# A change to a kernel

A Trainium2 kernel in raw Bass. Each change is traced through the code before it is run; then its result is given, and at the end why.

## The inputs

From the reference program:

~~~python
kernel_name = 'mk_seq_preln_d1_jaxref_r4_9ed6d1'
_drawn_inputs = setup_inputs
def setup_inputs(seed: int=0):
    np.random.seed(seed)
    _w = jnp.asarray
    def _L0_attn_setup():
        import jax, jax.numpy as jnp
        import numpy as np
        DIM = 256
        HEADS = 16
        DIM_HEAD = 64
        DIM_INNER = HEADS * DIM_HEAD
        def rms_norm(x, gamma):
            eps = 1e-12
            norm = jnp.maximum(jnp.linalg.norm(x, axis=-1, keepdims=True), eps)
            return x / norm * x.shape[-1] ** 0.5 * (gamma + 1.0)
        key = jax.random.key(seed)
        k1, k2, k3 = jax.random.split(key, 3)
        x = jax.random.normal(k1, (2, 512, DIM), dtype=jnp.float32)
        gamma = jnp.zeros((DIM,), dtype=jnp.float32)
        w_qkv = jax.random.normal(k2, (DIM, DIM_INNER * 3), dtype=jnp.float32) * DIM ** (-0.5)
        w_out = jax.random.normal(k3, (DIM_INNER, DIM), dtype=jnp.float32) * DIM_INNER ** (-0.5)
        return {'x': x, 'gamma': gamma, 'w_qkv': w_qkv, 'w_out': w_out}
    _L0_attn_in = _L0_attn_setup()
    def _L0_ffn_setup():
        import jax, jax.numpy as jnp
        import numpy as np
        NUM_EXPERTS = 8
        TOP_K = 2
        key = jax.random.key(seed)
        ks = jax.random.split(key, 4)
        B, S, H, F = (4, 1024, 256, 1024)
        x = jax.random.normal(ks[0], (B, S, H), dtype=jnp.float32)
        router_w = jax.random.normal(ks[1], (H, NUM_EXPERTS), dtype=jnp.float32) * 0.02
        w1 = jax.random.normal(ks[2], (H, F), dtype=jnp.float32) * 0.02
        b1 = jnp.zeros((F,), dtype=jnp.float32)
        w2 = jax.random.normal(ks[3], (F, H), dtype=jnp.float32) * 0.02
        b2 = jnp.zeros((H,), dtype=jnp.float32)
        return {'x': x, 'router_w': router_w, 'w1': w1, 'b1': b1, 'w2': w2, 'b2': b2}
    _L0_ffn_in = _L0_ffn_setup()
    _d = {'L0_attn_x': _L0_attn_in['x'], 'L0_attn_gamma': _L0_attn_in['gamma'], 'L0_attn_w_qkv': _L0_attn_in['w_qkv'], 'L0_attn_w_out': _L0_attn_in['w_out'], 'L0_ffn_router_w': _L0_ffn_in['router_w'], 'L0_ffn_w1': _L0_ffn_in['w1'], 'L0_ffn_b1': _L0_ffn_in['b1'], 'L0_ffn_w2': _L0_ffn_in['w2'], 'L0_ffn_b2': _L0_ffn_in['b2']}
    _x0 = _d['L0_attn_x']
    _d['L0_attn_x'] = jax.random.normal(jax.random.fold_in(jax.random.key(seed), 1), (8, 512, 256), dtype=_x0.dtype)
    del _x0
    return _d
def setup_inputs(seed=0):
    import zlib
    import numpy as np
    out = dict(_drawn_inputs(seed))
    spreads = {'L0_attn_gamma': (0.0, 0.416), 'L0_ffn_b1': (0.0, 0.1), 'L0_ffn_b2': (0.0, 0.1)}
    factors = {'L0_ffn_router_w': 8.0}
    for name, (base, spread) in spreads.items():
        noise = np.random.default_rng([zlib.crc32(name.encode()), seed]).standard_normal(out[name].shape)
        drawn = base * np.exp(spread * noise) if base else spread * noise
        out[name] = jnp.asarray(drawn.astype(out[name].dtype))
    for name, factor in factors.items():
        out[name] = (out[name] * factor).astype(out[name].dtype)
    return out
~~~

## The kernel

This version passes the check below.

~~~python
from contextlib import ExitStack
import concourse.bass as bass
from concourse import mybir
F32 = mybir.dt.float32
F32R = mybir.dt.float32r
ALU = mybir.AluOpType
ACT = mybir.ActivationFunctionType
AX = mybir.AxisListType
P = 128
B, SEQ, D = 8, 512, 256
HEADS, DH = 16, 64
INNER = HEADS * DH
FF = 1024
EXPERTS = 8
TT = SEQ // P
KT = D // P
FT = FF // P
PAIRS = HEADS // 2
NPAIR = B * PAIRS
NHEAD = B * HEADS
NUNIT = 2 * NHEAD
SPB = 2 * HEADS
LN_EPS = 1e-5
RMS_EPS = 1e-12
SCALE = DH ** -0.5
LN_SLOT = 13
FIRST_STEP = -10
LAST_STEP = NUNIT // 2 + 1
STEPS = NUNIT // 2
SPB_STEPS = SPB // 2
FIRST_SLOT = LN_SLOT - SPB
LAST_SLOT = NUNIT + 3
UP_SLOT = NUNIT
TAIL_UPS = 4
WARM = 26
PS_SCORE = (0, 2)
PS_PT_ODD = 4
PS_PT_EVEN = 6
PS_OUT = 5
PS_AUX = {1: 4, 2: 6, 3: 7}
PS_UP = (0, 1)
PS_XT = 2
PS_ROUTER = 4
PS_DOWN = (5, 6)
PS_LAST_OUT = (7, 6, 5, 4)
def plan_aux():
    plan, index, place_of = {}, {}, []
    for step in range(FIRST_STEP, LAST_STEP + 1):
        b, rel = divmod(step, SPB_STEPS)
        blocks = []
        if step == -4:
            blocks += [(1, "xt", 0, 0), (2, "xt", 0, 1)]
        if step == -3:
            blocks += [(1, "q", 0), (2, "k", 0)]
        if step == 0:
            blocks.append((3, "v", 0, 0))
        if step % 2 == 0 and step // 2 + 1 in range(1, NPAIR):
            blocks += [(1, "q", step // 2 + 1), (2, "k", step // 2 + 1)]
        if step % 4 == 3 and (step + 1) // 4 in range(1, NPAIR // 2):
            blocks.append((1, "v", (step + 1) // 4, 0))
        if step % 4 == 1 and step // 4 in range(NPAIR // 2):
            blocks.append((1, "v", step // 4, 1))
        if rel == 13 and 0 <= b < B:
            blocks += [(2, "xt", b + 1, 0), (3, "xt", b + 1, 1)]
        for half in range(2 * B - 1):
            since = step - (8 * half + 11)
            places = {0: 2, 2: 2, 4: 2, 6: 2} if half % 2 else {0: 2, 3: 3, 4: 2, 6: 2}
            if since in places:
                blocks.append((places[since], "out", half, list(places).index(since)))
        for place, *task in sorted(blocks):
            index[tuple(task)] = len(index)
            place_of.append(place)
            plan.setdefault(step, []).append((index[tuple(task)], place, *task))
    last_out = []
    for tile in range(TT):
        task = ("out", 2 * B - 1, tile)
        index[task] = len(index)
        last_out.append((index[task], 0, *task))
    return plan, index, place_of, last_out
def layer_kernel(nc, x, gamma_cols, w_qkv, w_out, router_w, w1, b1_cols, w2, b2_rows, ident, out):
    aux_at, aux_index, aux_place, last_out = plan_aux()
    x_v = x.rearrange("b (p t) d -> b p t d", t=TT)
    out_v = out.rearrange("b (p t) d -> b p t d", t=TT)
    x1_dram = nc.dram_tensor("x1_scratch", (B, P, TT, D), F32, kind="Internal").ap()
    wqkv_v = w_qkv.rearrange("(k p) n -> p k n", p=P)
    wout_v = w_out.rearrange("(k p) n -> p k n", p=P)
    w1_v = w1.rearrange("(k p) n -> p k n", p=P)
    w2_v = w2.rearrange("(k p) n -> p k n", p=P)
    rw_v = router_w.rearrange("(k p) e -> p k e", p=P)
    with ExitStack() as ctx:
        def sb(name, shape, dt, scope=ctx):
            return scope.enter_context(nc.sbuf_tensor(name, shape, dt))
        def sem(name):
            return ctx.enter_context(nc.semaphore(name))
        ps = ctx.enter_context(nc.psum_tensor("ps", [P, 8, 512], F32))
        wbig = [sb("wbig_hi", [P, KT * 3 * INNER], F32R), sb("wbig_lo", [P, KT * 3 * INNER], F32R)]
        wqkv = [w[:, :].rearrange("p (k n) -> p k n", k=KT) for w in wbig]
        w1s = [w[:, 0:KT * FF].rearrange("p (k n) -> p k n", k=KT) for w in wbig]
        w2s = [w[:, KT * FF:KT * FF + FT * D].rearrange("p (k n) -> p k n", k=FT) for w in wbig]
        identity = sb("identity", [P, P], F32)
        gain = sb("gain", [P, KT], F32)
        gamma_sb = sb("gamma_sb", [P, KT], F32)
        b1_sb = sb("b1_sb", [P, FT], F32)
        rw_sb = sb("rw_sb", [P, KT, EXPERTS], F32)
        rw_parts = sb("rw_parts", [P, KT, 2 * EXPERTS], F32R)
        halves = sb("halves", [P, 2, TT], F32)
        ln_stats = sb("ln_stats", [P, TT, 6], F32)
        ln_mv = sb("ln_mv", [P, TT, 2], F32)
        ln_var = sb("ln_var", [P, 2, TT], F32)
        ln_pow = sb("ln_pow", [P, 2, TT], F32)
        ln_std, ln_rstd = ln_pow[:, 0, :], ln_pow[:, 1, :]
        ln_norm = sb("ln_norm", [P, 3, TT], F32)
        ln_scale = sb("ln_scale", [P, TT], F32)
        wstage = sb("wstage", [P, 1024], F32)
        xin = sb("xin", [P, TT, D], F32)
        xres = sb("xres", [P, TT, D], F32)
        xn = sb("xn", [P, TT, D], F32)
        xT = [sb("xT_hi", [P, KT, SEQ], F32R), sb("xT_lo", [P, KT, SEQ], F32R)]
        QL, QH, KH, KL = range(4)
        nat = sb("nat", [P, 2, 4, SEQ], F32R)
        NPROB = 3
        prob = sb("prob", [P, NPROB, 1024], F32)
        pT = [sb("pT_hi", [P, 2, 2 * TT, 2 * P], F32R), sb("pT_lo", [P, 2, 2 * TT, 2 * P], F32R)]
        att = ctx.enter_context(ExitStack())
        vbuf = sb("vbuf", [P, 2, TT, 4, 2 * DH], F32R, att)
        wout = [sb("wout_hi", [P, PAIRS, D], F32R, att), sb("wout_lo", [P, PAIRS, D], F32R, att)]
        halves_out = sb("halves_out", [P, 2, 2, SEQ], F32, att)
        att_hi_v = sb("att_hi_v", [P, SEQ], F32, att)
        att_lo_v = sb("att_lo_v", [P, SEQ], F32, att)
        NATT = 7
        attT = [sb("attT_hi", [P, NATT, SEQ], F32R, att), sb("attT_lo", [P, NATT, SEQ], F32R, att)]
        negmax = sb("negmax", [P, 4, 2], F32, att)
        rowsum = sb("rowsum", [P, 4, 2], F32, att)
        rowinv = sb("rowinv", [P, 4, 2], F32, att)
        att.close()
        f_x1 = [xin[:, :, :], prob[:, 0, :].rearrange("p (t d) -> p t d", t=TT), xres[:, :, :]]
        f_x2 = xn
        f_xT = [(xT[0], nat[:, 0, 0:2]), (xT[1], nat[:, 0, 2:4])]
        f_h = [prob[:, 1, 0:SEQ], prob[:, 1, SEQ:2 * SEQ], prob[:, 2, 0:SEQ]]
        f_hT = [p[:, :, :, :].rearrange("p a k q -> p (a k q)").rearrange("p (f q) -> p f q", f=FT) for p in pT]
        ffn = ctx.enter_context(ExitStack())
        b2_sb = sb("b2_sb", [P, D], F32, ffn)
        f_y = sb("f_y", [P, 2, 2, D], F32, ffn)
        f_o = sb("f_o", [P, 2, TT, D], F32, ffn)
        r_logitT = sb("r_logitT", [2 * EXPERTS, SEQ], F32, ffn)
        r_half = sb("r_half", [P, TT, EXPERTS], F32, ffn)
        r_logit = sb("r_logit", [P, TT, EXPERTS], F32, ffn)
        r_max = sb("r_max", [P, TT], F32, ffn)
        r_shift = sb("r_shift", [P, TT, EXPERTS], F32, ffn)
        r_exp = sb("r_exp", [P, TT, EXPERTS], F32, ffn)
        r_sum = sb("r_sum", [P, TT], F32, ffn)
        r_inv = sb("r_inv", [P, TT], F32, ffn)
        r_prob = sb("r_prob", [P, TT, EXPERTS], F32, ffn)
        r_top = sb("r_top", [P, TT, 8], F32, ffn)
        r_tsum = sb("r_tsum", [P, TT], F32, ffn)
        r_tinv = sb("r_tinv", [P, TT], F32, ffn)
        r_pair = sb("r_pair", [P, TT, 2], F32, ffn)
        r_weight = sb("r_weight", [P, 2, TT], F32, ffn)
        ffn.close()
        s_const = sem("const_loaded")
        s_router = sem("router_weights_loaded")
        s_b2 = sem("b2_loaded")
        s_x = sem("x_loaded")
        s_xres = sem("residual_loaded")
        s_wload = [sem(f"weights_loaded{i}") for i in range(4)]
        s_warm = sem("warm_operand_set")
        s_whi = sem("weights_hi")
        s_wlo = sem("weights_lo")
        s_wlo_pool = sem("weights_lo_pool")
        s_half = sem("exponents_set")
        s_dve = sem("dve_step")
        s_var = sem("variance_ready")
        s_pow = sem("powers_ready")
        s_xn = sem("xn_ready")
        s_score = sem("scores_done")
        s_max = sem("rowmax_done")
        s_exp = sem("exp_done")
        s_inv = sem("rowinv_done")
        s_prob = sem("probabilities_normalised")
        s_pt = sem("probabilities_transposed")
        s_pthi = sem("pT_hi_done")
        s_ptlo = sem("pT_lo_done")
        s_pv = sem("pv_done")
        s_halves = sem("halves_out_copied")
        s_merge = sem("halves_regrouped")
        s_head = sem("pair_output_added")
        s_atthi = sem("attT_hi_done")
        s_att = sem("attT_done")
        s_auxfull = sem("aux_block_in_psum")
        s_auxhi = sem("aux_hi_done")
        s_aux = sem("aux_block_done")
        s_x1 = sem("x1_stored")
        s_fx1 = [sem(f"f_x1_loaded{i}") for i in range(3)]
        s_fx2 = sem("f_x2_ready")
        s_fxt = sem("f_x2_transposed")
        s_fxthi = sem("f_xT_hi")
        s_fxtlo = sem("f_xT_lo")
        s_frm = sem("router_product")
        s_flt = sem("router_product_copied")
        s_frt = sem("router_logits")
        s_frs = sem("router_shifted")
        s_fre = sem("router_exp")
        s_up = sem("up_done")
        s_gelu = sem("gelu_done")
        s_hhi = sem("hidden_hi")
        s_hlo = sem("hidden_lo")
        s_down = sem("down_done")
        s_fy = sem("down_read")
        s_fo = sem("ffn_out_ready")
        s_out = [sem(f"out_stored{i}") for i in range(2)]
        block = ctx.enter_context(nc.Block())
        def aux_bank(block_no):
            last = block_no - last_out[0][0]
            if last >= 0:
                return PS_LAST_OUT[last]
            return PS_AUX[aux_place[block_no]]
        N_CONST = 2
        N_CHUNKS = 12
        def weight_chunk(i):
            if i < 6:
                cols, k = i // 2, i % 2
                c = slice(cols * INNER, (cols + 1) * INNER)
                return wqkv_v[:, k, c], [w[:, k, c] for w in wqkv]
            if i < 8:
                c = slice((i - 6) * 4, (i - 6) * 4 + 4)
                return wout_v[:, c, :], [w[:, c, :].rearrange("p k n -> p (k n)") for w in wout]
            if i < 10:
                return w1_v[:, i - 8, :], [w[:, i - 8, :] for w in w1s]
            c = slice((i - 10) * 4, (i - 10) * 4 + 4)
            return w2_v[:, c, :], [w[:, c, :].rearrange("p k n -> p (k n)") for w in w2s]
        stage_of = [0, 1, 2, 3, 0, 1] + [3] * (N_CHUNKS - 6)
        nth_in_stage = [stage_of[:i].count(stage_of[i]) for i in range(N_CHUNKS)]
        POOL_CHUNKS = (2, 3, 6, 7, 8, 9, 10, 11)
        slot_of_chunks = {FIRST_SLOT + 4: [0], FIRST_SLOT + 9: [1], -9: [2, 3], -6: [4], -4: [5], 6: [6], 10: [7]}
        slot_of_chunks.update({NUNIT - 6: [8], NUNIT - 4: [9], NUNIT - 2: [10], NUNIT + 2: [11]})
        HIDDEN_SLOTS = [UP_SLOT + 2, UP_SLOT + 3]
        def weight_stage(i):
            return prob[:, stage_of[i], :] if stage_of[i] < NPROB else wstage[:, :]
        def wait_weight_loaded(eng, i):
            eng.wait_ge(s_wload[stage_of[i]], 16 * (nth_in_stage[i] + 1))
        def wait_weight_split(eng, i):
            if i in POOL_CHUNKS:
                eng.wait_ge(s_wlo_pool, POOL_CHUNKS.index(i) + 1)
            else:
                eng.wait_ge(s_wlo, i + 1 - sum(j < i for j in POOL_CHUNKS))
        def load_weight(sp, i):
            if nth_in_stage[i]:
                wait_weight_split(sp, max(j for j in range(i) if stage_of[j] == stage_of[i]))
            sp.dma_start(weight_stage(i), weight_chunk(i)[0]).then_inc(s_wload[stage_of[i]], 16)
        def weight_slots(slot):
            return slot_of_chunks.get(slot, [])
        def ln_task(slot):
            b, step = divmod(slot - LN_SLOT, SPB)
            return (b + 1, step) if step < 9 and 0 <= b + 1 <= B else None
        def aux_of(step):
            blocks = aux_at.get(step, [])
            return [block for block in blocks if block[1] == 1], [block for block in blocks if block[1] > 1]
        def odd_tiles(n):
            t, u = divmod(n, 2)
            return [[p[:, t % 2, :, u * P + r * DH:u * P + (r + 1) * DH] for p in pT] for r in range(2)]
        def even_tile(n):
            t, u = divmod(n, 2)
            return [p[:, t % 2, :, u * P:(u + 1) * P].rearrange("p a (r q) -> p a r q", r=2) for p in pT]
        def v_slots(quad, t):
            return vbuf[:, quad % 2, t].rearrange("p (g h) (x d) -> p g (h x) d", g=2, x=2)
        def bank_blocks(bank):
            return ps[:, bank, :].rearrange("p (a q) -> p a q", a=2 * TT)
        def two_bank_blocks(bank):
            return ps[:, bank:bank + 2, :].rearrange("p r (a q) -> p a r q", a=2 * TT)
        @block.sync
        def _(sp):
            sp.dma_start(xin[:, :, :], x_v[0]).then_inc(s_x, 16)
            load_weight(sp, 0)
            sp.dma_start(identity[:, :], ident).then_inc(s_const, 16)
            sp.dma_start(gamma_sb[:, :], gamma_cols).then_inc(s_const, 16)
            for i in range(1, 7):
                load_weight(sp, i)
            sp.dma_start(b1_sb[:, :], b1_cols).then_inc(s_router, 16)
            for k in range(KT):
                sp.dma_start(rw_sb[:, k, :], rw_v[:, k, :]).then_inc(s_router, 16)
            def regroup(pair):
                src = halves_out[:, pair % 2]
                sp.wait_ge(s_halves, 2 * pair + 2)
                if pair >= 1:
                    sp.wait_ge(s_att, pair)
                sp.dma_start(att_hi_v[0:DH, :], src[0:DH, 0, :]).then_inc(s_merge, 16)
                sp.dma_start(att_hi_v[DH:P, :], src[DH:P, 1, :]).then_inc(s_merge, 16)
                sp.dma_start(att_lo_v[0:DH, :], src[DH:P, 0, :]).then_inc(s_merge, 16)
                sp.dma_start(att_lo_v[DH:P, :], src[0:DH, 1, :]).then_inc(s_merge, 16)
            for slot in range(FIRST_SLOT, LAST_SLOT + 1):
                b, rel = divmod(slot, SPB)
                if rel == 24 and b + 2 < B:
                    sp.wait_ge(s_xn, b + 2)
                    sp.dma_start(xin[:, :, :], x_v[b + 2]).then_inc(s_x, 16)
                if rel == 24 and b + 2 == B:
                    sp.wait_ge(s_xn, B)
                    sp.wait_ge(s_x1, 16)
                    sp.dma_start(f_x1[0], x1_dram[0]).then_inc(s_fx1[0], 16)
                pair = (slot - 7) // 4
                if rel % 4 == 3 and 0 <= pair < NPAIR:
                    regroup(pair)
                if rel == 19 and 1 <= b < B:
                    sp.wait_ge(s_aux, aux_index[("out", 2 * b - 1, TT - 1)] + 1)
                    sp.dma_start(x1_dram[b - 1], xres[:, :, :]).then_inc(s_x1, 16)
                if rel == 20 and 0 <= b < B:
                    if b >= 1:
                        sp.wait_ge(s_x1, 16 * b)
                    sp.dma_start(xres[:, :, :], x_v[b]).then_inc(s_xres, 16)
                for i in weight_slots(slot - 1):
                    if 6 < i + 1 < N_CHUNKS:
                        load_weight(sp, i + 1)
            def load_x1(c):
                sp.dma_start(f_x1[c % 3], x1_dram[c]).then_inc(s_fx1[c % 3], 16)
            def store_out(c, part):
                sp.wait_ge(s_fo, 2 * c + part + 1)
                sp.dma_start(out_v[c][:, 2 * part:2 * part + 2], f_o[:, c % 2, 2 * part:2 * part + 2])\
                    .then_inc(s_out[c % 2], 16)
            sp.wait_ge(s_pt, 2 * NUNIT)
            load_x1(1)
            sp.wait_ge(s_pv, STEPS)
            sp.dma_start(b2_sb[:, :], b2_rows).then_inc(s_b2, 16)
            sp.wait_ge(s_aux, aux_index[("out", 2 * B - 1, TT - 1)] + 1)
            sp.dma_start(x1_dram[B - 1], xres[:, :, :]).then_inc(s_x1, 16)
            sp.wait_ge(s_x1, 16 * B)
            load_x1(2)
            for c in range(B):
                store_out(c, 0)
                store_out(c, 1)
                if c + 3 < B:
                    load_x1(c + 3)
            for i in range(2):
                sp.wait_ge(s_out[i], 32 * (B // 2))
        @block.tensor
        def _(pe):
            def products(dst, stationary, moving, first, last):
                terms = [(0, 0), (1, 0), (0, 1)]
                for n, (i, j) in enumerate(terms):
                    ins = pe.matmul(dst, stationary[i], moving[j], start=first and n == 0,
                                    stop=last and n == len(terms) - 1)
                return ins
            def scores(n):
                pair, tile = divmod(n, TT)
                if tile == 0:
                    pe.wait_ge(s_aux, aux_index[("k", pair)] + 1)
                if n >= 2:
                    pe.wait_ge(s_exp, 2 * (n - 2) + 2)
                q0 = tile * P
                part = nat[:, pair % 2]
                for q_part, k_part in ((QH, KH), (QL, KH)):
                    for h in range(2):
                        rows = slice(h * DH, (h + 1) * DH)
                        pe.matmul(ps[:, PS_SCORE[n % 2] + h, :], part[rows, q_part, q0:q0 + P], part[rows, k_part, :],
                                  start=q_part == QH, stop=False)
                for h in range(2):
                    rows = slice(h * DH, (h + 1) * DH)
                    pe.matmul(ps[:, PS_SCORE[n % 2] + h, :], part[rows, QH, q0:q0 + P], part[rows, KL, :],
                              start=False, stop=True).then_inc(s_score, 1)
            def transpose_prob(n):
                pe.wait_ge(s_prob, 2 * n + 2)
                bank = PS_PT_ODD if n % 2 else PS_PT_EVEN
                step = (n + 3) // 2 if n % 2 else (n + 2) // 2
                before_first, before_rest = aux_of(step - 1)
                if n % 2:
                    if before_first:
                        pe.wait_ge(s_aux, before_first[-1][0] + 1)
                    elif n >= 2:
                        pe.wait_ge(s_ptlo, 2 * (n - 2) + 2)
                    if step >= 3:
                        pe.wait_ge(s_halves, step - 2)
                else:
                    if before_rest:
                        pe.wait_ge(s_aux, before_rest[-1][0] + 1)
                    if n >= 2:
                        pe.wait_ge(s_ptlo, 2 * (n - 2) + 2)
                for a in range(2 * TT):
                    for r in range(2):
                        rows = slice(r * DH, (r + 1) * DH)
                        ins = pe.transpose(ps[:, bank + r, a * DH:(a + 1) * DH],
                                           prob[rows, n % NPROB, a * P:(a + 1) * P], identity[rows, rows])
                        if a == 2 * TT - 1:
                            ins.then_inc(s_pt, 1)
            def weighted_values(t):
                pair = t // 2
                quad = pair // 2
                pe.wait_ge(s_ptlo, 4 * t + 4)
                pe.wait_ge(s_aux, aux_index[("v", quad, 1)] + 1)
                for h in range(2):
                    for part in range(2):
                        for k in range(TT):
                            ins = pe.matmul(ps[:, PS_OUT, h * 2 * P:(h + 1) * 2 * P],
                                            vbuf[:, quad % 2, k, pair % 2 * 2 + h, :],
                                            pT[part][:, t % 2, h * TT + k, :], start=part == 0 and k == 0,
                                            stop=part == 1 and k == TT - 1)
                ins.then_inc(s_pv, 1)
            def aux(step, block_no, place, kind, *args):
                tile = 2 * step - 3 if place == 1 else 2 * step - 2
                same_bank = [j + 1 for j in range(block_no) if aux_bank(j) == aux_bank(block_no)]
                if place and 0 <= tile < NUNIT:
                    pe.wait_ge(s_ptlo, 2 * tile + (1 if place == 1 else 2))
                elif same_bank:
                    pe.wait_ge(s_aux, same_bank[-1])
                if kind in "qk" and args[0] == 0:
                    pe.wait_ge(s_aux, aux_index[("xt", 0, KT - 1)] + 1)
                elif kind in "qkv" and block_no >= 4:
                    pe.wait_ge(s_aux, max(j for (name, *_), j in aux_index.items() if name == "xt" and j < block_no) + 1)
                bank = ps[:, aux_bank(block_no), :]
                if kind == "xt":
                    b, k = args
                    if b < B:
                        pe.wait_ge(s_xn, b + 1)
                    else:
                        pe.wait_ge(s_fx2, 1)
                    if b == 0:
                        pe.wait_ge(s_const, 16 * N_CONST)
                    for t in range(TT):
                        ins = pe.transpose(bank[:, t * P:(t + 1) * P], xn[:, t, k * P:(k + 1) * P],
                                           identity[:, :])
                elif kind in "qk":
                    pair, = args
                    base = (kind == "k") * INNER + pair % PAIRS * P
                    wait_weight_split(pe, 1 if kind == "q" else 3)
                    if kind == "k":
                        pe.wait_ge(s_whi, 4)
                    for k in range(KT):
                        ins = products(bank, [w[:, k, base:base + P] for w in wqkv],
                                       [v[:, k, :] for v in xT], k == 0, k == KT - 1)
                elif kind == "v":
                    quad, part = args
                    base = 2 * INNER + quad % (PAIRS // 2) * 4 * DH
                    wait_weight_split(pe, 5)
                    for t in range(2):
                        c = (2 * part + t) * P
                        for k in range(KT):
                            ins = products(bank[:, t * D:(t + 1) * D], [v[:, k, c:c + P] for v in xT],
                                           [w[:, k, base:base + 4 * DH] for w in wqkv], k == 0, k == KT - 1)
                elif kind == "out":
                    half, tile = args
                    wait_weight_split(pe, 7)
                    for j in range(4):
                        pair = 4 * half + j
                        if tile == 0:
                            pe.wait_ge(s_att, pair + 1)
                        ins = products(bank[:, 0:D],
                                       [a[:, pair % NATT, tile * P:(tile + 1) * P] for a in attT],
                                       [w[:, pair % PAIRS, :] for w in wout], j == 0, j == 3)
                ins.then_inc(s_auxfull, 1)
            def wait_x2_split(c):
                if c == 0:
                    pe.wait_ge(s_aux, aux_index[("xt", B, KT - 1)] + 1)
                else:
                    pe.wait_ge(s_fxtlo, c)
            def transpose_x2(c):
                pe.wait_ge(s_fx2, c + 1)
                if c >= 2:
                    pe.wait_ge(s_fxtlo, c - 1)
                for k in range(KT):
                    for t in range(TT):
                        ins = pe.transpose(ps[:, PS_XT + k, t * P:(t + 1) * P],
                                           f_x2[:, t, k * P:(k + 1) * P], identity[:, :])
                ins.then_inc(s_fxt, 1)
            def route(c):
                wait_x2_split(c)
                if c >= 1:
                    pe.wait_ge(s_frs, c)
                for k in range(KT):
                    for part in range(2):
                        ins = pe.matmul(ps[0:2 * EXPERTS, PS_ROUTER, :], rw_parts[:, k, :],
                                        f_xT[part][c % 2][:, k, :], start=k == 0 and part == 0,
                                        stop=k == KT - 1 and part == 1)
                ins.then_inc(s_frm, 1)
            def transpose_logits(c):
                pe.wait_ge(s_flt, c + 1)
                for t in range(TT):
                    ins = pe.transpose(ps[:, PS_ROUTER, t * 2 * EXPERTS:(t + 1) * 2 * EXPERTS],
                                       r_logitT[:, t * P:(t + 1) * P], identity[0:2 * EXPERTS, 0:2 * EXPERTS])
                ins.then_inc(s_frt, 1)
            def up(c, f):
                n = c * FT + f
                if n == 0:
                    wait_x2_split(0)
                    wait_weight_split(pe, 9)
                    pe.wait_ge(s_exp, 2 * NUNIT - 2)
                if n >= 2:
                    pe.wait_ge(s_gelu, n - 1)
                for k in range(KT):
                    ins = products(ps[:, PS_UP[n % 2], :], [w[:, k, f * P:(f + 1) * P] for w in w1s],
                                   [v[c % 2][:, k, :] for v in f_xT], k == 0, k == KT - 1)
                ins.then_inc(s_up, 1)
            def down(c, tile):
                part, t = divmod(tile, 2)
                if c >= 1 and t == 0:
                    pe.wait_ge(s_fy, 2 * (c - 1) + part + 1)
                for f in range(FT):
                    if tile == 0:
                        pe.wait_ge(s_hlo, c * FT + f + 1)
                    ins = products(ps[:, PS_DOWN[part], t * D:(t + 1) * D],
                                   [h[:, f, tile * P:(tile + 1) * P] for h in f_hT],
                                   [w[:, f, :] for w in w2s], f == 0, f == FT - 1)
                if t == 1:
                    ins.then_inc(s_down, 1)
            pe.wait_ge(s_warm, 1)
            for n in range(WARM):
                pe.matmul(ps[:, PS_SCORE[1], :], pT[0][:, 0, 0, 0:P], pT[0][:, 0, 0:2, :], start=True, stop=True)
            for step in range(FIRST_STEP, LAST_STEP + 1):
                first, rest = aux_of(step)
                tail = 2 * step - UP_SLOT
                if 0 <= 2 * step - 3 < NUNIT:
                    transpose_prob(2 * step - 3)
                for n in (2 * step, 2 * step + 1):
                    if 0 <= n < NUNIT:
                        scores(n)
                if 0 <= 2 * step - 2 < NUNIT:
                    transpose_prob(2 * step - 2)
                for block_of_aux in first:
                    aux(step, *block_of_aux)
                if 0 <= tail < TAIL_UPS:
                    up(0, tail)
                if 0 <= step - 2 < STEPS:
                    weighted_values(step - 2)
                for block_of_aux in rest:
                    aux(step, *block_of_aux)
                if 0 <= tail < TAIL_UPS:
                    up(0, tail + 1)
            route(0)
            for c in range(B):
                for f in range(TAIL_UPS if c == 0 else 0, FT):
                    up(c, f)
                    if c == 0 and f == TAIL_UPS:
                        transpose_logits(0)
                if c == 0:
                    for block_of_out in last_out:
                        if block_of_out == last_out[-1]:
                            pe.wait_ge(s_frs, 1)
                        aux(LAST_STEP + 1, *block_of_out)
                    wait_weight_split(pe, N_CHUNKS - 1)
                if c + 1 < B:
                    transpose_x2(c + 1)
                if c == 0:
                    pe.wait_ge(s_aux, len(aux_index))
                down(c, 0)
                down(c, 1)
                if c + 1 < B:
                    route(c + 1)
                down(c, 2)
                if c + 1 < B:
                    transpose_logits(c + 1)
                down(c, 3)
        @block.scalar
        def _(act):
            def aux_hi(block_no, place, kind, *args):
                if kind == "out":
                    return
                act.wait_ge(s_auxfull, block_no + 1)
                bank = ps[:, aux_bank(block_no), :]
                if kind == "xt":
                    b, k = args
                    scale = gain[:, k:k + 1] if b < B else 1.0
                    ins = act.activation(xT[0][:, k, :], bank, ACT.Copy, scale=scale)
                elif kind == "q":
                    pair, = args
                    if pair >= 2:
                        act.wait_ge(s_score, 2 * TT * (pair - 1))
                    ins = act.activation(nat[:, pair % 2, QH, :], bank, ACT.Copy, scale=SCALE)
                elif kind == "k":
                    pair, = args
                    ins = act.activation(nat[:, pair % 2, KH, :], bank, ACT.Copy)
                elif kind == "v":
                    quad, part = args
                    if part == 0 and quad >= 2:
                        act.wait_ge(s_pv, 4 * (quad - 1))
                    for t in range(2):
                        ins = act.activation(v_slots(quad, 2 * part + t)[:, :, 0::3, :],
                                             bank[:, t * D:(t + 1) * D].rearrange("p (g h d) -> p g h d", g=2, h=2),
                                             ACT.Copy)
                ins.then_inc(s_auxhi, 1)
            def x2_hi(c):
                act.wait_ge(s_fxt, c)
                act.activation(f_xT[0][c % 2][:, :, :], ps[:, PS_XT:PS_XT + 2, :], ACT.Copy).then_inc(s_fxthi, 1)
            def transposed_hi(n):
                t = n // 2
                act.wait_ge(s_pt, 2 * n + 2)
                if n % 2 == 0:
                    if t >= 2:
                        act.wait_ge(s_pv, t - 1)
                    act.activation(even_tile(n)[0], two_bank_blocks(PS_PT_EVEN), ACT.Copy).then_inc(s_pthi, 2)
                    return
                for r in range(2):
                    act.activation(odd_tiles(n)[r][0], bank_blocks(PS_PT_ODD + r), ACT.Copy).then_inc(s_pthi, 1)
            def exp(n):
                act.wait_ge(s_max, n + 1)
                if n >= NPROB:
                    act.wait_ge(s_pt, 2 * (n - NPROB) + 2)
                for j in range(2):
                    act.activation(prob[:, n % NPROB, j * SEQ:(j + 1) * SEQ],
                                   ps[:, PS_SCORE[n % 2] + j, :], ACT.Exp,
                                   bias=negmax[:, n % 4, j:j + 1], accum_out=rowsum[:, n % 4, j:j + 1])\
                        .then_inc(s_exp, 1)
            def copy_halves(t):
                pair, part = divmod(t, 2)
                act.wait_ge(s_pv, t + 1)
                if part == 0 and pair >= 2:
                    act.wait_ge(s_merge, 64 * (pair - 1))
                act.activation(halves_out[:, pair % 2, :, part * 2 * P:(part + 1) * 2 * P],
                               ps[:, PS_OUT, :].rearrange("p (h q) -> p h q", h=2), ACT.Copy).then_inc(s_halves, 1)
            def gelu(n):
                act.wait_ge(s_up, n + 1)
                if n >= 3:
                    act.wait_ge(s_hlo, n - 2)
                act.activation(f_h[n % 3], ps[:, PS_UP[n % 2], :], ACT.Gelu_apprx_tanh,
                               bias=b1_sb[:, n % FT:n % FT + 1]).then_inc(s_gelu, 1)
            def split_weights(slot):
                for i in weight_slots(slot):
                    wait_weight_loaded(act, i)
                    act.activation(weight_chunk(i)[1][0], weight_stage(i), ACT.Copy).then_inc(s_whi, 1)
            for step in range(FIRST_STEP, LAST_STEP + 1):
                for block_of_aux in aux_of(step - 1)[1]:
                    aux_hi(*block_of_aux)
                if 0 <= 2 * step - 3 < NUNIT:
                    transposed_hi(2 * step - 3)
                if 0 <= 2 * step - 2 < NUNIT:
                    transposed_hi(2 * step - 2)
                if 0 <= 2 * step < NUNIT:
                    exp(2 * step)
                split_weights(2 * step)
                for block_of_aux in aux_of(step)[0]:
                    aux_hi(*block_of_aux)
                if 0 <= 2 * step - UP_SLOT < TAIL_UPS:
                    gelu(2 * step - UP_SLOT)
                if 0 <= step - 2 < STEPS:
                    copy_halves(step - 2)
                if 0 <= 2 * step + 1 < NUNIT:
                    exp(2 * step + 1)
                split_weights(2 * step + 1)
                if 0 <= 2 * step - UP_SLOT < TAIL_UPS:
                    gelu(2 * step + 1 - UP_SLOT)
            def copy_logits(c):
                act.wait_ge(s_frm, c + 1)
                act.activation(r_logitT[:, :], ps[0:2 * EXPERTS, PS_ROUTER, :], ACT.Copy).then_inc(s_flt, 1)
            def router_exp(c):
                act.wait_ge(s_frs, c + 1)
                act.activation(r_exp[:, :, :], r_shift[:, :, :], ACT.Exp).then_inc(s_fre, 1)
            copy_logits(0)
            for c in range(B):
                for f in range(TAIL_UPS if c == 0 else 0, FT):
                    gelu(c * FT + f)
                if c == 0:
                    router_exp(0)
                if c + 1 < B:
                    x2_hi(c + 1)
                    copy_logits(c + 1)
                    router_exp(c + 1)
        @block.gpsimd
        def _(pool):
            pool.memset(halves[:, 0, :], 0.5).then_inc(s_half, 1)
            pool.memset(halves[:, 1, :], -0.5).then_inc(s_half, 1)
            pool.wait_ge(s_half, 2)
            def powers(n):
                pool.wait_ge(s_var, n + 1)
                pool.tensor_tensor(ln_pow[:, :, :], ln_var[:, :, :], halves[:, :, :], ALU.pow).then_inc(s_pow, 1)
            def times(dst, src, scalar):
                return pool.tensor_scalar(dst, src, scalar, 1.0, ALU.mult, ALU.mult)
            def hidden_hi(n):
                c, f = divmod(n, FT)
                pool.wait_ge(s_gelu, n + 1)
                if c == 0 and f in (0, TT):
                    pool.wait_ge(s_pv, NHEAD - 1 + f // TT)
                if c >= 1 and f == 0:
                    pool.wait_ge(s_down, 2 * c)
                pool.tensor_scalar(f_hT[0][:, f, :], f_h[n % 3], 1.0, 1.0, ALU.mult, ALU.mult)\
                    .then_inc(s_hhi, 1)
            def normalise_prob(n):
                pool.wait_ge(s_inv, n + 1)
                for j in range(2):
                    p = prob[:, n % NPROB, j * SEQ:(j + 1) * SEQ]
                    times(p, p, rowinv[:, n % 4, j:j + 1]).then_inc(s_prob, 1)
            def attention_out(pair):
                pool.wait_ge(s_merge, 64 * (pair + 1))
                pool.tensor_tensor(att_hi_v[:, :], att_hi_v[:, :], att_lo_v[:, :], ALU.add).then_inc(s_head, 1)
                pool.wait_ge(s_head, pair + 1)
                if pair >= NATT:
                    pool.wait_ge(s_aux, aux_index[("out", (pair - NATT) // 4, TT - 1)] + 1)
                times(attT[0][:, pair % NATT, :], att_hi_v[:, :], 1.0).then_inc(s_atthi, 1)
                pool.wait_ge(s_atthi, pair + 1)
                pool.tensor_tensor(attT[1][:, pair % NATT, :], att_hi_v[:, :], attT[0][:, pair % NATT, :],
                                   ALU.subtract).then_inc(s_att, 1)
            for step in range(FIRST_STEP, LAST_STEP + 1):
                if 0 <= 2 * step - 1 < NUNIT:
                    normalise_prob(2 * step - 1)
                if step % 2 == 0 and 0 <= step // 2 - 2 < NPAIR:
                    attention_out(step // 2 - 2)
                if 0 <= 2 * step < NUNIT:
                    normalise_prob(2 * step)
                for slot in (2 * step, 2 * step + 1):
                    task = ln_task(slot)
                    if task and task[1] == 4:
                        powers(task[0])
                    for i in weight_slots(slot):
                        if i in POOL_CHUNKS:
                            pool.wait_ge(s_whi, i + 1)
                            hi_part, lo_part = weight_chunk(i)[1]
                            pool.tensor_tensor(lo_part, weight_stage(i), hi_part, ALU.subtract)\
                                .then_inc(s_wlo_pool, 1)
                    if slot in HIDDEN_SLOTS:
                        hidden_hi(HIDDEN_SLOTS.index(slot))
            attention_out(NPAIR - 1)
            for c in range(B):
                for f in range(len(HIDDEN_SLOTS) if c == 0 else 0, FT):
                    hidden_hi(c * FT + f)
                    if c == 0 and f == TT:
                        powers(B + 1)
                if c + 2 < B:
                    powers(B + c + 2)
        @block.vector
        def _(dve):
            chain = [0]
            def link(ins):
                chain[0] += 1
                ins.then_inc(s_dve, 1)
                dve.wait_ge(s_dve, chain[0])
            dve.memset(pT[0][:, 0, 0:2, :].bitcast(F32), 0.0).then_inc(s_warm, 1)
            def statistics_step(src, t, last):
                ins = dve.bn_stats(ln_stats[:, t, :], src)
                if last:
                    link(ins)
                    for tile in range(TT):
                        ins = dve.bn_aggr(ln_mv[:, tile, :], ln_stats[:, tile, :])
                    link(ins)
                    dve.tensor_copy(ln_var[:, 0, :], ln_mv[:, :, 1])
                    dve.tensor_scalar(ln_var[:, 1, :], ln_mv[:, :, 1], LN_EPS, None, ALU.add).then_inc(s_var, 1)
            def attention_scale():
                root = float(D) ** 0.5
                link(dve.scalar_tensor_tensor(ln_norm[:, 0, :], ln_std, root, ln_rstd,
                                              ALU.mult, ALU.mult))
                link(dve.tensor_scalar(ln_norm[:, 1, :], ln_norm[:, 0, :], RMS_EPS, None, ALU.max))
                link(dve.reciprocal(ln_norm[:, 2, :], ln_norm[:, 1, :]))
                link(dve.scalar_tensor_tensor(ln_scale[:, :], ln_rstd, root, ln_norm[:, 2, :],
                                              ALU.mult, ALU.mult))
            def normalise(dst, src, t, scale):
                return dve.tensor_scalar(dst, src, ln_mv[:, t, 0:1], scale[:, t:t + 1], ALU.subtract, ALU.mult)
            def lo(dst, full, hi, scale=None):
                if scale is None:
                    return dve.tensor_tensor(dst, full, hi, ALU.subtract)
                return dve.scalar_tensor_tensor(dst, full, scale, hi, ALU.mult, ALU.subtract)
            def aux_done(block_no, place, kind, *args):
                bank = ps[:, aux_bank(block_no), :]
                if kind == "out":
                    half, tile = args
                    dve.wait_ge(s_auxfull, block_no + 1)
                    if half % 2 == 0:
                        dve.wait_ge(s_xres, 16 * (half // 2 + 1))
                    else:
                        dve.wait_ge(s_aux, aux_index[("out", half - 1, tile)] + 1)
                    dve.tensor_tensor(xres[:, tile, :], bank[:, 0:D], xres[:, tile, :], ALU.add)\
                        .then_inc(s_aux, 1)
                    return
                hi_no = sum(1 for k in range(block_no + 1) if aux_kind[k] != "out")
                dve.wait_ge(s_auxhi, hi_no)
                if kind == "xt":
                    k = args[1]
                    scale = gain[:, k:k + 1] if args[0] < B else None
                    ins = lo(xT[1][:, k, :], bank, xT[0][:, k, :], scale)
                elif kind == "q":
                    part = nat[:, args[0] % 2]
                    ins = lo(part[:, QL, :], bank, part[:, QH, :], SCALE)
                elif kind == "k":
                    part = nat[:, args[0] % 2]
                    ins = lo(part[:, KL, :], bank, part[:, KH, :])
                else:
                    quad, part = args
                    for t in range(2):
                        slots = v_slots(quad, 2 * part + t)
                        ins = lo(slots[:, :, 1:3, :],
                                 bank[:, t * D:(t + 1) * D].rearrange("p (g h d) -> p g h d", g=2, h=2),
                                 slots[:, :, 0::3, :])
                ins.then_inc(s_aux, 1)
            aux_kind = [task[0] for task in aux_index]
            def ffn_stats(c, t):
                if t == 0:
                    dve.wait_ge(s_fx1[c % 3], 16 * (c // 3 + 1))
                statistics_step(f_x1[c % 3][:, t, :], t, t == TT - 1)
            def ffn_normalise(c):
                dve.wait_ge(s_pow, B + c + 1)
                if c >= 2:
                    dve.wait_ge(s_fxt, c - 1)
                for t in range(TT):
                    ins = normalise(f_x2[:, t, :], f_x1[c % 3][:, t, :], t, ln_rstd)
                ins.then_inc(s_fx2, 1)
            def ffn_split(c):
                dve.wait_ge(s_fxthi, c)
                lo(f_xT[1][c % 2][:, :, :], ps[:, PS_XT:PS_XT + 2, :], f_xT[0][c % 2][:, :, :]).then_inc(s_fxtlo, 1)
            def transposed_lo(n):
                if n % 2 == 0:
                    hi_part, lo_part = even_tile(n)
                    dve.wait_ge(s_pthi, 2 * n + 2)
                    lo(lo_part, two_bank_blocks(PS_PT_EVEN), hi_part).then_inc(s_ptlo, 2)
                    return
                for r in range(2):
                    hi_part, lo_part = odd_tiles(n)[r]
                    dve.wait_ge(s_pthi, 2 * n + r + 1)
                    lo(lo_part, bank_blocks(PS_PT_ODD + r), hi_part).then_inc(s_ptlo, 1)
            def row_max(n):
                dve.wait_ge(s_score, 2 * n + 2)
                dve.tensor_reduce(negmax[:, n % 4, :], ps[:, PS_SCORE[n % 2]:PS_SCORE[n % 2] + 2, :],
                                  AX.X, ALU.max, negate=True).then_inc(s_max, 1)
            def row_inverse(n):
                dve.wait_ge(s_exp, 2 * n + 2)
                dve.reciprocal(rowinv[:, n % 4, :], rowsum[:, n % 4, :]).then_inc(s_inv, 1)
            def hidden_lo(n):
                dve.wait_ge(s_hhi, n + 1)
                lo(f_hT[1][:, n % FT, :], f_h[n % 3], f_hT[0][:, n % FT, :]).then_inc(s_hlo, 1)
            def slot_tasks(slot):
                if slot in HIDDEN_SLOTS:
                    hidden_lo(HIDDEN_SLOTS.index(slot))
                for i in weight_slots(slot):
                    if i in POOL_CHUNKS:
                        continue
                    dve.wait_ge(s_whi, i + 1)
                    hi_part, lo_part = weight_chunk(i)[1]
                    lo(lo_part, weight_stage(i), hi_part).then_inc(s_wlo, 1)
                task = ln_task(slot)
                if task:
                    b, step = task
                    xb = xin[:, :, :]
                    if step == 0 and b == B:
                        dve.wait_ge(s_fx1[0], 16)
                    elif step == 0:
                        dve.wait_ge(s_x, 16 * (b + 1))
                    if step < 4:
                        statistics_step(xb[:, step, :], step, step == 3)
                    elif step == 6 and b == B:
                        ffn_normalise(0)
                    elif step == 5 and b < B:
                        dve.wait_ge(s_pow, b + 1)
                        attention_scale()
                        if b == 0:
                            dve.wait_ge(s_const, 16 * N_CONST)
                            dve.tensor_scalar(gain[:, :], gamma_sb[:, :], 1.0, None, ALU.add)
                    elif step == 8 and b == B:
                        dve.wait_ge(s_router, 16 * (KT + 1))
                        link(dve.tensor_copy(rw_parts[:, :, 0:EXPERTS], rw_sb[:, :, :]))
                        link(lo(rw_parts[:, :, EXPERTS:], rw_sb[:, :, :], rw_parts[:, :, 0:EXPERTS]))
                    elif step in (6, 8) and b < B:
                        for t in (step - 6, step - 5):
                            ins = normalise(xn[:, t, :], xb[:, t, :], t, ln_scale)
                        if step == 8:
                            ins.then_inc(s_xn, 1)
            for step in range(FIRST_STEP, LAST_STEP + 2):
                if 0 <= 2 * step - 1 < NUNIT:
                    row_inverse(2 * step - 1)
                for block_of_aux in aux_of(step - 1)[1]:
                    aux_done(*block_of_aux)
                if 0 <= 2 * step - 3 < NUNIT:
                    transposed_lo(2 * step - 3)
                if 0 <= 2 * step < NUNIT:
                    row_max(2 * step)
                if 0 <= 2 * step - 2 < NUNIT:
                    transposed_lo(2 * step - 2)
                slot_tasks(2 * step)
                if 0 <= 2 * step < NUNIT:
                    row_inverse(2 * step)
                if 0 <= 2 * step + 1 < NUNIT:
                    row_max(2 * step + 1)
                for block_of_aux in aux_of(step)[0]:
                    aux_done(*block_of_aux)
                slot_tasks(2 * step + 1)
            def routing_shift(c):
                dve.wait_ge(s_frt, c + 1)
                logits = ps[:, PS_ROUTER, 0:TT * 2 * EXPERTS].rearrange("p (t e) -> p t e", t=TT)
                link(dve.tensor_copy(r_half[:, :, :], logits[:, :, EXPERTS:]))
                link(dve.tensor_tensor(r_logit[:, :, :], logits[:, :, 0:EXPERTS], r_half[:, :, :], ALU.add))
                link(dve.tensor_reduce(r_max[:, :], r_logit[:, :, :], AX.X, ALU.max))
                dve.tensor_tensor(r_shift[:, :, :], r_logit[:, :, :],
                                  r_max[:, :].unsqueeze(2).broadcast_to((P, TT, EXPERTS)),
                                  ALU.subtract).then_inc(s_frs, 1)
            def routing_weight(c):
                dve.wait_ge(s_fre, c + 1)
                link(dve.reduce_sum(r_sum[:, :], r_exp[:, :, :], AX.X))
                link(dve.reciprocal(r_inv[:, :], r_sum[:, :]))
                link(dve.tensor_tensor(r_prob[:, :, :], r_exp[:, :, :],
                                       r_inv[:, :].unsqueeze(2).broadcast_to((P, TT, EXPERTS)), ALU.mult))
                for t in range(TT):
                    ins = dve.max(r_top[:, t, :], r_prob[:, t, :])
                link(ins)
                link(dve.tensor_tensor(r_tsum[:, :], r_top[:, :, 0], r_top[:, :, 1], ALU.add))
                link(dve.reciprocal(r_tinv[:, :], r_tsum[:, :]))
                link(dve.tensor_tensor(r_pair[:, :, :], r_top[:, :, 0:2],
                                       r_tinv[:, :].unsqueeze(2).broadcast_to((P, TT, 2)), ALU.mult))
                link(dve.tensor_tensor(r_weight[:, c % 2, :], r_pair[:, :, 0], r_pair[:, :, 1], ALU.add))
            def finish(c, part):
                if c == 0 and part == 0:
                    dve.wait_ge(s_b2, 16)
                dve.wait_ge(s_down, 2 * c + part + 1)
                if part == 0 and c >= 2:
                    dve.wait_ge(s_out[c % 2], 32 * (c // 2))
                y = f_y[:, part]
                dve.tensor_tensor(y, ps[:, PS_DOWN[part], :].rearrange("p (t d) -> p t d", t=2),
                                  b2_sb[:, :].unsqueeze(1).broadcast_to((P, 2, D)), ALU.add).then_inc(s_fy, 1)
                dve.wait_ge(s_fy, 2 * c + part + 1)
                for t in range(2):
                    tile = 2 * part + t
                    ins = dve.scalar_tensor_tensor(f_o[:, c % 2, tile, :], y[:, t, :],
                                                   r_weight[:, c % 2, tile:tile + 1],
                                                   f_x1[c % 3][:, tile, :], ALU.mult, ALU.add)
                ins.then_inc(s_fo, 1)
            for c in range(B):
                first = len(HIDDEN_SLOTS) if c == 0 else 0
                for f in range(first, FT):
                    hidden_lo(c * FT + f)
                    if c == 0 and f in (2, 3):
                        for t in (0, 1):
                            ffn_stats(1, 2 * (f - 2) + t)
                    if c == 0 and f == 4:
                        routing_shift(0)
                if c == 0:
                    ffn_normalise(1)
                    for block_of_out in last_out:
                        aux_done(*block_of_out)
                    routing_weight(0)
                if c + 1 < B:
                    ffn_split(c + 1)
                if c + 2 < B:
                    for t in range(TT):
                        ffn_stats(c + 2, t)
                    ffn_normalise(c + 2)
                if c + 1 < B:
                    routing_shift(c + 1)
                finish(c, 0)
                if c + 1 < B:
                    routing_weight(c + 1)
                finish(c, 1)
def kernel(**inputs):
    import numpy as np
    import concourse.bacc as bacc
    from concourse.bass_utils import run_bass_kernel_spmd
    get = lambda name: np.asarray(inputs[name])
    arrays = {
        "x": get("L0_attn_x"),
        "gamma_cols": np.ascontiguousarray(get("L0_attn_gamma").reshape(KT, P).T),
        "w_qkv": get("L0_attn_w_qkv"),
        "w_out": get("L0_attn_w_out"),
        "router_w": get("L0_ffn_router_w"),
        "w1": get("L0_ffn_w1"),
        "b1_cols": np.ascontiguousarray(get("L0_ffn_b1").reshape(FT, P).T),
        "w2": get("L0_ffn_w2"),
        "b2_rows": np.ascontiguousarray(np.broadcast_to(get("L0_ffn_b2"), (P, D))),
        "ident": np.eye(P, dtype=np.float32),
    }
    arrays = {f"in_{k}": np.ascontiguousarray(v) for k, v in arrays.items()}
    nc = bacc.Bacc("TRN2", target_bir_lowering=False, num_devices=1)
    args = [nc.dram_tensor(k, v.shape, mybir.dt.from_np(v.dtype), kind="ExternalInput").ap()
            for k, v in arrays.items()]
    out = nc.dram_tensor("out_y", (B, SEQ, D), F32, kind="ExternalOutput").ap()
    layer_kernel(nc, *args, out)
    result = run_bass_kernel_spmd(nc, [arrays], core_ids=[0])
    return result.results[0]["out_y"]
~~~

## The check

Each version is built for the chip and then run in the instruction-level simulator with its race detector on. The run must end, and the outputs must be finite and agree with the reference within bounds. A version can fail by a data race, a semaphore race, a deadlock, NaN or inf, wrong values, a read of memory that it has not written, or a refusal by the build. The simulator fills memory that was never written with NaN and refuses most reads of bytes that still belong to an earlier tile.

## Change 1, to the kernel above

~~~diff
--- before.py
+++ after.py
@@ -230,7 +230,7 @@
             return w2_v[:, c, :], [w[:, c, :].rearrange("p k n -> p (k n)") for w in w2s]
         stage_of = [0, 1, 2, 3, 0, 1] + [3] * (N_CHUNKS - 6)
         nth_in_stage = [stage_of[:i].count(stage_of[i]) for i in range(N_CHUNKS)]
-        POOL_CHUNKS = (2, 3, 6, 7, 8, 9, 10, 11)
+        POOL_CHUNKS = (2, 3, 5, 6, 7, 8, 9, 10, 11)
         slot_of_chunks = {FIRST_SLOT + 4: [0], FIRST_SLOT + 9: [1], -9: [2, 3], -6: [4], -4: [5], 6: [6], 10: [7]}
         slot_of_chunks.update({NUNIT - 6: [8], NUNIT - 4: [9], NUNIT - 2: [10], NUNIT + 2: [11]})
         HIDDEN_SLOTS = [UP_SLOT + 2, UP_SLOT + 3]
~~~

### Trace

1. The diff has one hunk. `POOL_CHUNKS` gains 5. This touches chunk 5 (V weights, k=1), its stage `prob[:, 1, :]`, its destination `wbig_lo`, the counts of `s_wlo` and `s_wlo_pool`, and the engine that subtracts. No shape, PSUM bank or allocation changes.

2. Counts. `s_wlo_pool` order is now 2,3,5,6,7,8,9,10,11, giving waits of 1,2,3,4,5,6,7,8,9. The vector queue keeps 0,1,4: chunk 4 needs 5 - 2 = 3, chunk 1 needs 2. Pool walks slots -9, -4, 6, 10 and on, so increments arrive in the tuple's order. `i in POOL_CHUNKS: continue` removes the vector subtraction, so nothing is done twice. The counts agree.

3. Deadlock? Pool at slot -4 (step -2) waits `s_whi >= 6`. ScalarE raises it in its own step -2 from `split_weights(-4)`, after `wait_weight_loaded(act, 5)`. The load of chunk 5 waits for chunk 1 (`s_wlo >= 2`), set at slot FIRST_SLOT + 9 = -10. Load 6 waits for chunk 3, pool count 2. None of these needs Pool's third increment. No cycle.

4. Operands. Pool reads `weight_stage(5)` and the hi part and writes the lo part, all in SBUF, with the same `tensor_tensor` subtract form as chunks 2 and 3. GpSimd has no PSUM operand here. Legal.

5. Does the first V product still see chunk 4's lo half? `wait_weight_split(pe, 5)` used to mean `s_wlo >= 4`, covering chunk 4 as well; now it means `s_wlo_pool >= 3`, which does not. V block 6 runs on TensorE in step 0 after `scores(0)`, which waits `s_aux >= 4` (block 3 is k of pair 0). VectorE finishes block 3 at the head of its step -2, behind chunk 4's subtraction in `slot_tasks(-6)` of step -3. VectorE is strict FIFO by the Trainium skill's PSUM page, and the increment sits on the later instruction of the same stream. The V product is therefore covered through `s_aux`. Hi halves 4 and 5 are covered by Pool's `s_whi >= 6`.

6. Who overwrites the stage next? `stage_of[5]` is 1, so the source is `prob[:, 1, :]`. The next writer is `exp(1)`, ScalarE in step 0, into `prob[:, 1 % 3, ...]`. Its waits are `act.wait_ge(s_max, 2)`; the `s_pt` wait needs n >= 3 and is skipped. In the earlier version VectorE's read of the stage came before `row_max(1)` on the same queue, so `s_max >= 2` covered it. Now the reader is Pool.

7. Is Pool's read ordered by another chain? `row_max(1)` waits `s_score >= 4`. TensorE's `scores(1)` has no wait of its own (n < 2), and `scores(0)` waits `s_aux >= 4`. Before these, k of pair 0 waits `wait_weight_split(pe, 3)`, that is `s_wlo_pool >= 2`: chunks 2 and 3 only. The wait for 3 is in the V block, after both scores in TensorE's order. VectorE's waits up to `row_max(1)` are `s_exp`, `s_score`, `s_auxhi`, `s_whi` and the early `s_pow >= 1`, whose Pool instruction is at slot -15, before chunk 5.

8. ScalarE's own remaining waits before `exp(1)`: `exp(0)` on `s_max >= 1`; the hi copy of q of pair 1 on `s_auxfull >= 5`. TensorE's block 4 waits `s_aux >= 3` for bank 4 and `s_wlo >= 2`; neither includes Pool's third increment. `exp(1)` does not wait on `s_prob`, so `normalise_prob(0)`, which follows chunk 5 on Pool, gives no order. No chain exists.

9. Width of the window: ScalarE's hi copy of chunk 5 releases Pool, and ScalarE's next work is `exp(0)`, the q copy, then `exp(1)`. Pool's subtraction covers 1024 fp32 with two inputs; the Trainium skill's GPSIMD page gives about 2.6 cycles per element at 1.2 GHz, about 2.2 us. Three ScalarE operations of 512 columns take a comparable time. The overlap is real on some schedules; the missing order holds on all.

10. Contrast with the other stages: chunk 2's `prob[:, 2, :]` is released by the k block's pool wait for 2, which precedes the scores. Chunk 4's `prob[:, 0, :]` is still read on VectorE before `row_max(0)`. Chunks 6 to 11 use `wstage`, whose reload waits follow the new counts. Only slot 1 of `prob` is exposed.

11. Weighing: counts, legality, progress and V operands hold. The fault is an unordered pair: Pool reading `prob[:, 1, :]` for chunk 5 and ScalarE's `exp(1)` writing it. A race detector should report it before any wrong lo weight can be compared. The forecast is a data race.

Verdict before the run: it fails with a data race (chance of passing: 4 in 100).

### Result

The version failed with a data race.

~~~text
RaceCondition: Single-core race (core 0)
WRITE(prob) without proper synchronization with prior op READ(prob) which is Pool instruction #11, but this WRITE is only synchronized with Pool instructions through #10.
Prior Instruction I-17248 :  PL TensorTensor wait:S[weights_hi]>=6 out=[dt.float32r@wbig_lo_set+5120:[[6144, 128], [1, 1024]]] in=[dt.float32@prob_set+1024:[[3072, 128], [1, 1024]], dt.float32r@wbig_hi_set+5120:[[6144, 128], [1, 1024]]] op=AluOpType.subtract  update:S[weights_lo_pool]++1
Current Instruction I-14322 : ACT Activation wait:S[rowmax_done]>=2 out=[dt.float32@prob_set+1024:[[3072, 128], [1, 512]], dt.float32@rowsum_set+2:[[8, 128], [1, 1]]] in=[dt.float32@ps_set+1024:[[4096, 128], [1, 512]], dt.float32@negmax_set+2:[[8, 128], [1, 1]], 1, 0] func=ActivationFunctionType.Exp  update:S[exp_done]++1
~~~

## Trying a fix

Steps 6 to 8 found this fault. Pool instruction #11 is chunk 5's subtraction, reading `prob[:, 1, :]` (prob_set+1024); the writer is `exp(1)`, waiting only for rowmax_done >= 2. It also needs weights_lo_pool >= 3, because `POOL_CHUNKS` now holds 5. ScalarE is the overwriter, so the wait belongs there.

~~~diff
--- before.py
+++ after.py
@@ -589,4 +589,6 @@
             def exp(n):
                 act.wait_ge(s_max, n + 1)
+                if n == stage_of[5]:
+                    wait_weight_split(act, 5)
                 if n >= NPROB:
                     act.wait_ge(s_pt, 2 * (n - NPROB) + 2)
~~~

`exp(1)` now waits for `s_wlo_pool >= 3`, the increment carried by Pool's subtraction of chunk 5, so the read precedes the write. Pool needs `s_whi >= 6`, which ScalarE raises in step -2, before `exp(1)` in step 0, so no cycle forms. Chunk 6 increments later on Pool, so the count is safe. Chunk 4 stays covered through VectorE's order. The remaining risk is a second pair hidden by the first report, and none is visible. Chance of passing: 94 in 100.

The patched version passed the check.

The run confirms that the added `s_wlo_pool >= 3` wait removes the reported race and that no second fault shows in the simulator; the patched version was not run on a chip. It is a cure: the overwriter waits for the increment of the reading instruction itself, only at `n == 1`. It gives up any overlap between Pool's chunk 5 subtraction and `exp(1)`, and keeps the move to Pool.

## Why change 1 failed

The rule comes from the code and the message: a buffer's next writer must be ordered behind its last reader. In the passing kernel VectorE did chunk 5's subtraction at slot -4, before `row_max(1)` on its in-order queue, so `s_max` carried the order.

The Trainium skill's overview says engines run in parallel and synchronize only through semaphores. A late Pool read on a chip could therefore take exponentials in place of weights and spoil the lo half of the V weights; whether timing exposes it was not run.

The trace in hindsight. The forecast before the run was right, by the real cause. Steps 6 to 8 decided it.

Step 7 has one false list: "VectorE's waits up to `row_max(1)` are `s_exp`, `s_score`, `s_auxhi`, `s_whi` and the early `s_pow >= 1`". The queue also waits on `s_x`, `s_const` and, through `link`, `s_dve`. None carries Pool's third increment, so the conclusion stands.

Step 9 rests on estimated durations; the result shows the missing order, not an overlap in time. The failing run bears out the conclusion of step 8 that no chain exists. The patched version supplies the missing order with one wait and passes, which agrees with step 10 that only slot 1 of `prob` was exposed.

To carry over. When work that reads a shared staging buffer moves to another engine, find the buffer's next writer and check that one of its waits, or a wait ahead of it on its queue, includes the new reader's completion, directly or through a chain. Updating the waits of the result's consumers does not by itself protect the source.
